# A change to a kernel

A Trainium2 kernel in raw Bass. Each change is traced through the code before it is run; then its result is given, and at the end why.

## The inputs

From the reference program:

~~~python
kernel_name = 'mk_flamingo_gated_d4_seqx_r4_6bbbd5'
~~~

The reference program's inputs, by name, type and shape:

~~~text
x: float32 [8, 256, 256]
ctx_1024: float32 [8, 77, 256]
mask_BxSxS2_bf1: bool [8, 256, 77]
g_xattn: float32 [4]
g_ffn: float32 [4]
L0_xattn_Wq: float32 [256, 256]
L0_xattn_bq: float32 [256]
L0_xattn_Wk: float32 [256, 256]
L0_xattn_bk: float32 [256]
L0_xattn_Wv: float32 [256, 256]
L0_xattn_bv: float32 [256]
L0_xattn_Wo: float32 [256, 256]
L0_xattn_bo: float32 [256]
L0_ffn_router_w: float32 [256, 8]
L0_ffn_router_b: float32 [8]
L0_ffn_sw1: float32 [256, 512]
L0_ffn_sb1: float32 [512]
L0_ffn_sw2: float32 [512, 256]
L0_ffn_sb2: float32 [256]
L0_ffn_rw1: float32 [8, 256, 512]
L0_ffn_rb1: float32 [8, 512]
L0_ffn_rw2: float32 [8, 512, 256]
L0_ffn_rb2: float32 [8, 256]
L1_xattn_Wq: float32 [256, 1024]
L1_xattn_Wkv: float32 [256, 2048]
L1_xattn_Wo: float32 [1024, 256]
L1_xattn_null_kv: float32 [2, 64]
L1_xattn_q_scale: float32 [64]
L1_xattn_k_scale: float32 [64]
L1_xattn_ln_in_g: float32 [256]
L1_xattn_ln_in_b: float32 [256]
L1_xattn_ln_ctx_g: float32 [256]
L1_xattn_ln_ctx_b: float32 [256]
L1_xattn_ln_out_g: float32 [256]
L1_xattn_ln_out_b: float32 [256]
L1_ffn_Wr: float32 [256, 8]
L1_ffn_br: float32 [8]
L1_ffn_W1: float32 [8, 256, 1024]
L1_ffn_b1: float32 [8, 1024]
L1_ffn_W2: float32 [8, 1024, 256]
L1_ffn_b2: float32 [8, 256]
L2_xattn_Wq: float32 [256, 1024]
L2_xattn_bq: float32 [1024]
L2_xattn_Wk: float32 [256, 1024]
L2_xattn_bk: float32 [1024]
L2_xattn_Wv: float32 [256, 1024]
L2_xattn_bv: float32 [1024]
L2_xattn_Wo: float32 [1024, 256]
L2_xattn_bo: float32 [256]
L2_ffn_gate_W: float32 [8, 256]
L2_ffn_gate_b: float32 [8]
L2_ffn_wi_W: float32 [1024, 256]
L2_ffn_wi_b: float32 [1024]
L2_ffn_wo_W: float32 [256, 1024]
L2_ffn_wo_b: float32 [256]
L2_ffn_lora_A: float32 [8, 4, 256]
L2_ffn_lora_B: float32 [8, 1024, 4]
L3_xattn_Wq: float32 [256, 256]
L3_xattn_bq: float32 [256]
L3_xattn_Wk: float32 [256, 256]
L3_xattn_bk: float32 [256]
L3_xattn_Wv: float32 [256, 256]
L3_xattn_bv: float32 [256]
L3_xattn_Wo: float32 [256, 256]
L3_xattn_bo: float32 [256]
L3_ffn_gate_w: float32 [8, 256]
L3_ffn_gate_bias: float32 [8]
L3_ffn_w1: float32 [8, 256, 256]
L3_ffn_w3: float32 [8, 256, 256]
L3_ffn_w2: float32 [8, 256, 256]
L3_ffn_sw1: float32 [512, 256]
L3_ffn_sw3: float32 [512, 256]
L3_ffn_sw2: float32 [256, 512]
~~~

## The kernel

This version passes the check below. Parts that the changes do not touch are left out, as marked.

~~~python
from contextlib import ExitStack
import concourse.bass as bass
import numpy as np
from concourse import mybir
F32 = mybir.dt.float32
# ... lines 6 to 11 stand in the diff
P = 128
NBATCH = 8
SEQ = 256
D = 256
DC = D // P
TOKENS = NBATCH * SEQ
TILES = TOKENS // P
TPB = SEQ // P
CTX = 77
# ... lines 21 to 28 left out
BLOCK = 256
BLOCKS = (2 * TOKENS + 8 * (BLOCK - 1)) // BLOCK
MARKS = 2 * BLOCKS + 1
# ... lines 32 to 47 left out
class Tally:
# ... lines 49 to 55 left out
    def value(self):
        return self.i * self.per + (self.base + self.k)
class Step:
# ... lines 59 to 62 left out
    def did(self, ins):
        self.t.add(ins)
    def then(self, ins):
        self.t.add(ins)
        self.engine.wait_ge(self.t.sem, self.t.value())
# ... lines 68 to 71 left out
def build(nc, dram, out, stages):
    with ExitStack() as whole:
# ... lines 74 to 81 left out
        def resident(name, shape, dt=F32):
            return whole.enter_context(nc.sbuf_tensor(name, shape, dt))
        psum = whole.enter_context(nc.psum_tensor("psum", [P, 8, BANK], F32))
        x = resident("residual", [P, TILES, D])
        ident = resident("identity", [P, P])
        half = resident("half", [P, TILES])
        zero = resident("zero", [P, 1])
        half32 = resident("half32", [P, TPB * HEADS])
        ctxT = resident("ctx_features", [P, DC, NBATCH * CTX])
        g_all = resident("g_all", [P, 8])
        tg = resident("tg", [P, 8])
        rank = resident("ranks", [P, TILES, 8])
        stats = resident("stats", [P, TILES, 6])
        mv = resident("mv", [P, TILES, 2])
        var = resident("var", [P, TILES])
# ... lines 97 to 103 stand in the diff
        homes.update(rows_room(nc, stages))
# ... lines 105 to 111 stand in the diff
            env["slots"] = nc.dram_tensor("slots", (2 * TOKENS + BLOCKS * BLOCK, D), F32, kind="Internal").ap()
        env["context_ready"] = False
        env["out"] = out
# ... lines 115 to 117 left out
        for (_, a), (_, f), following in zip(attentions, expert_layers, [n for kind, n in attentions[1:]] + [None]):
            with ExitStack() as pair:
                front = front_part(env, pair, f)
                with ExitStack() as scope:
                    attention_layer(env, scope, a, front)
                clear_semaphores()
                with ExitStack() as scope:
                    ffn_layer(env, scope, f, following, front)
# ... lines 126 to 136 left out
def shared_room(nc, stages):
    homes = {}
    for kind, n in stages:
# ... lines 140 to 149 left out
        elif cfg.get("routed"):
            hc = UNIT // P // (2 if cfg["act"] == "silu" else 1)
            takes = [[(f"{k}{q}", [P, hc, BLOCK], F32R) for k in ("hidden_h", "hidden_l") for q in range(2)]
                     + [(f"block_rows{q}", [P, BLOCK // P, D], F32) for q in range(2)]
# ... lines 154 to 160 stand in the diff
                     + [("w2h0", [P, UNIT // P, D], F32R)]]
        for rows in takes:
            with ExitStack() as room:
                for k, shape, dt in rows:
                    homes[name, k] = room.enter_context(nc.sbuf_tensor(f"{name}_{k}_home", shape, dt))
    return homes
def rows_room(nc, stages):
    homes = {}
    for kind, n in stages:
        cfg = (ATTN if kind == "a" else FFN)[n]
        with ExitStack() as room:
            homes[cfg["name"], "xT"] = room.enter_context(nc.sbuf_tensor(f"{cfg['name']}_xT_home", [P, DC, TOKENS], F32))
    return homes
# ... lines 174 to 179 left out
def rows_part(env, n, sb, xn, depth, bank, stated):
# ... lines 181 to 184 left out
    xT = env["homes"][name, "xT"]
    banks, places = depth
    sems = {k: env["sem"](f"{name}r_{k}") for k in (
        "loaded", "chain", "var_done", "rooted", "rstd_done", "once", "stats2", "x_normed", "x_turned", "x_out")}
# ... lines 189 to 195 left out
    def variance(dve, k, tiles):
        step = Step(dve, sems["chain"], base=k)
# ... lines 198 to 209 left out
    def invert(dve, k):
        dve.wait_ge(sems["rooted"], k + 1)
        nc.vector.reciprocal(rstd[:], rstd[:]).then_inc(sems["rstd_done"], 1)
    def normalise(dve, k, b):
# ... lines 214 to 216 left out
        for tile in range(b * TPB, (b + 1) * TPB):
            last = nc.vector.tensor_scalar(xn(tile), x[:, tile, :], mv[:, tile, 0:1], rstd[:, tile:tile + 1],
                                           ALU.subtract, ALU.mult)
# ... lines 220 to 278 left out
def context_part(env, n, sb, work, weights_loaded, rows):
    cfg = ATTN[n]
    nc, dram, psum, ident = env["nc"], env["dram"], env["psum"], env["ident"]
    name, hd, keys = cfg["name"], cfg["hd"], cfg["keys"]
    inner = HEADS * hd
    NC = inner // P
    keysT, values = (env["homes"][name, k] for k in ("keysT", "values"))
    own, rope = cfg["l2norm"], cfg["rope"]
    HALF = NBATCH // 2 * CTX
# ... lines 288 to 292 left out
    if own:
# ... lines 294 to 307 left out
        source = ctxnT
    else:
# ... lines 310 to 312 left out
        source = env["ctxT"]
# ... lines 314 to 327 left out
    sems = {k: env["sem"](f"{name}c_{k}") for k in (
        "early_in", "loaded", "null_in", "weights_in", "late_in", "chain", "cleared", "k_ready", "k_out", "v_ready", "v_out",
        "shaped", "bias_scaled", "cstats", "cvar_done", "crstd_done", "ctxn_done", "ctx_turned", "ctx_out", "squares",
        "squared", "rooted", "inverted", "k_normed", "kn_turned", "kn_out")}
# ... lines 332 to 579 left out
    def key_scales(dve):
        step = Step(dve, sems["chain"])
# ... lines 582 to 587 left out
    def narrow_keys(dve):
        step = Step(dve, sems["chain"])
# ... lines 590 to 592 left out
        wide = [P, NC * NBATCH, CTX]
# ... lines 594 to 602 left out
    def own_squares(dve, combine_to, combine_end):
        step = Step(dve, sems["chain"])
# ... lines 605 to 610 left out
        for b in range(NBATCH):
            dve.wait_ge(sems["rooted"], b + 1)
            nc.vector.reciprocal(rn[b % 3][:], rn[b % 3][:]).then_inc(sems["inverted"], 1)
# ... lines 614 to 653 left out
def emit_statistics(nc, dve, source, into, stats_done, var_done, rows=P, tiles=TILES, ready=False):
    stats, mv, var = into["stats"], into["mv"], into["var"]
    if not ready:
        for t in range(tiles):
            last = nc.vector.bn_stats(stats[0:rows, t, :], source[0:rows, t, :])
# ... lines 659 to 661 left out
        last = nc.vector.bn_aggr(mv[0:rows, t, :], stats[0:rows, t, :])
# ... lines 663 to 665 left out
def front_part(env, pair, n):
# ... lines 667 to 673 left out
    gate = env["tg"][:, 4 + n:5 + n]
    def sb(nm, shape, dt=F32):
        return pair.enter_context(nc.sbuf_tensor(f"{name}_{nm}", shape, dt))
    wr, rb = sb("wr", [P, DC, NR]), sb("rb", [P, E])
    logits = sb("logits", [P, TILES, E])
    xT = env["homes"][name, "xT"]
    loads = [(wr[:, :, 0:E + LR], dram[f"{name}_wr"]), (rb[:], dram[f"{name}_rb"].partition_broadcast(P))]
    if LR:
# ... lines 682 to 687 stand in the diff
        f["xn_ring"] = sb("xn", [P, 2, TPB, D])
        f["low_rank"] = sb("low_rank", [P, TILES, NR - E])
        xn = lambda b: f["xn_ring"][:, b % 2]
        HC = UNIT // P
        with ExitStack() as room:
            for s in range(2):
                f[f"w1raw{s}"] = room.enter_context(nc.sbuf_tensor(f"{name}_w1raw{s}", [P, DC, UNIT], F32))
                f[f"w2raw{s}"] = room.enter_context(nc.sbuf_tensor(f"{name}_w2raw{s}", [P, HC, D], F32))
                loads += [(f[f"w1raw{s}"][:], dram[f"{name}_w1"][s]), (f[f"w2raw{s}"][:], dram[f"{name}_w2"][s])]
        with ExitStack() as room:
            f["hl"] = room.enter_context(nc.sbuf_tensor(f"{name}_hl", [P, 2, HC, CHUNK], F32R))
# ... lines 699 to 713 left out
    sems = {k: env["sem"](f"{name}f_{k}") for k in (
        "loaded", "stored", "chain", "var_done", "rstd_done", "normed", "row_gated", "row_added", "turned", "staged",
        "routed", "logits_out")}
    step = {}
# ... lines 718 to 730 left out
    def variance(dve, b):
        chain = step.setdefault("chain", Step(dve, sems["chain"]))
        for tile in range(b * TPB, (b + 1) * TPB):
            last = nc.vector.bn_stats(stats[:, tile, :], x[:, tile, :])
        chain.then(last)
        for tile in range(b * TPB, (b + 1) * TPB):
            last = nc.vector.bn_aggr(mv[:, tile, :], stats[:, tile, :])
        chain.then(last)
# ... lines 739 to 743 left out
    def normalise(dve, b):
# ... lines 745 to 747 left out
        for h in range(TPB):
            tile = b * TPB + h
            last = nc.vector.tensor_scalar(xn(b)[:, h, :], x[:, tile, :], mv[:, tile, 0:1], rstd[:, tile:tile + 1],
                                           ALU.subtract, ALU.mult)
        last.then_inc(sems["normed"], 1)
    def gate_row(pool):
        pool.wait_ge(sems["loaded"], 16 * len(loads))
        nc.gpsimd.tensor_tensor(row[:], row[:], gate.to_broadcast([P, D]), ALU.mult).then_inc(sems["row_gated"], 1)
    def add_row(pool, b):
# ... lines 757 to 759 left out
        nc.gpsimd.tensor_tensor(x[:, tiles(b), :], x[:, tiles(b), :], row[:].unsqueeze(1).to_broadcast([P, TPB, D]),
# ... lines 761 to 782 left out
    def logits_out(dve, b, bank):
# ... lines 784 to 789 left out
        else:
            last = nc.vector.tensor_tensor(logits[:, tiles(b), :], made[:, :, 0:E],
                                           rb[:].unsqueeze(1).to_broadcast([P, TPB, E]), ALU.add)
# ... lines 793 to 795 left out
    f.update(load=load, store=store, variance=variance, power=power, normalise=normalise, turn=turn,
             turned_out=turned_out, route=route, logits_out=logits_out, turned_left=sems["staged"],
             logits_left=sems["logits_out"], gate_row=gate_row if row is not None else None, add_row=add_row)
    return f
def ffn_layer(env, scope, n, following, front):
    cfg = FFN[n]
    nc = env["nc"]
    def sb(name, shape, dt=F32):
        return scope.enter_context(nc.sbuf_tensor(f"{cfg['name']}_{name}", shape, dt))
    routed = cfg.get("routed", False)
    t = dict(front=front, last=following is None)
# ... lines 807 to 813 stand in the diff
        t["xh"], t["xl"] = (env["homes"][cfg["name"], k] for k in ("xh", "xl"))
        t["u3"] = sb("u3", [96, TOKENS], F32R)
    t["work"] = {"ctxnT": sb("spare", [P, DC * NBATCH * CTX])} if following is not None and own_follows(n) else {}
    r_sync, r_vector = (find_rows if routed else choose_low_rank)(env, scope, n, t)
    e_sync, e_gpsimd, e_tensor, e_scalar, e_vector, credits = (routed_experts if routed else experts)(env, scope, n, t)
    tables = (lambda name, shape, dt=F32: sb(f"c_{name}", shape, dt)) if routed else carve(
        front["xn_ring"][:].rearrange("p r t d -> p (r t d)"))
    if following is not None:
        rows = rows_part(env, following, tables, *t["rows_places"](ATTN[following]), t["stated"])
# ... lines 823 to 861 left out
class Choice:
    def __init__(self, env, n, sb, sems, logits):
        nc, E = env["nc"], FFN[n]["experts"]
        self.nc, self.sems, self.logits, self.rank = nc, sems, logits, env["rank"]
        self.a, self.b, self.c, self.oh1, self.oh2 = (sb(nm, [P, TILES, E]) for nm in ("ra", "rexp", "rc", "oh1", "oh2"))
        self.m1, self.m2 = sb("m1", [P, TILES]), sb("m2", [P, TILES])
    def over(self, v):
        return v.unsqueeze(2).to_broadcast([P, TILES, 8])
    def shift(self, dve, step):
        nc = self.nc
        step.then(nc.vector.tensor_reduce(self.m1[:], self.logits[:], AX.X, ALU.max))
        nc.vector.tensor_tensor(self.a[:], self.logits[:], self.over(self.m1[:]), ALU.subtract).then_inc(
            self.sems["shifted"], 1)
    def exponentials(self, act):
        act.wait_ge(self.sems["shifted"], 1)
        self.nc.scalar.activation(self.b[:], self.a[:], ACT.Exp).then_inc(self.sems["exped"], 1)
    def softmax_rows(self, dve, step, dst):
        nc = self.nc
        self.shift(dve, step)
        dve.wait_ge(self.sems["exped"], 1)
        step.then(nc.vector.tensor_reduce(self.m2[:], self.b[:], AX.X, ALU.add))
        step.then(nc.vector.reciprocal(self.m2[:], self.m2[:]))
        step.then(nc.vector.tensor_tensor(dst[:], self.b[:], self.over(self.m2[:]), ALU.mult))
    def first_largest(self, step, dst, values):
        nc = self.nc
        step.then(nc.vector.tensor_reduce(self.m1[:], values[:], AX.X, ALU.max))
        step.then(nc.vector.tensor_tensor(dst[:], values[:], self.over(self.m1[:]), ALU.is_equal))
        step.then(nc.vector.tensor_tensor(dst[:], dst[:], self.rank[:], ALU.mult))
        step.then(nc.vector.tensor_reduce(self.m2[:], dst[:], AX.X, ALU.max))
        step.then(nc.vector.tensor_tensor(dst[:], dst[:], self.over(self.m2[:]), ALU.is_equal))
    def second_largest(self, step, values, spare):
        step.then(self.nc.vector.scalar_tensor_tensor(spare[:], self.oh1[:], -HUGE, values[:], ALU.mult, ALU.add))
        self.first_largest(step, self.oh2, spare)
# ... lines 895 to 908 stand in the diff
    m2 = choose.m2
    thresholds, up_to = sb("thresholds", [P, E, 8]), sb("up_to", [P, E, E])
    block_index = sb("block_index", [P, BLOCKS, E])
    totals, scan, behind = (sb(nm, [P, TILES, E]) for nm in ("totals", "scan", "behind"))
    spread8 = sb("spread8", [P, E, 8])
    used, ends, starts = (sb(nm, [P, E]) for nm in ("used", "ends", "starts"))
# ... lines 915 to 925 stand in the diff
        t["slot_of"], unfilled = sb("slot_of", [P, 2 * BLOCKS], I32), sb("unfilled", [P, 2 * BLOCKS])
    t.update({k: sems[k] for k in ("rows_done", "blocks_done", "table_done", "slots_done")}, exponentials=choose.exponentials)
    def sync(sp):
        for dst, src in consts:
            sp.dma_start(dst, src).then_inc(sems["consts"], 16)
    def choose_two(dve, step):
        if n in (0, 3):
            choose.softmax_rows(dve, step, c)
            values = c
            if n == 3:
                step.then(nc.vector.tensor_tensor(b[:], c[:], rb[:].unsqueeze(1).to_broadcast([P, TILES, E]), ALU.add))
                values = b
        else:
            values = logits
        choose.first_largest(step, oh1, values)
        choose.second_largest(step, values, a)
# ... lines 942 to 958 stand in the diff
        step.then(nc.vector.tensor_copy(totals[:].rearrange("p t e -> p (t e)"),
                                        psum[:, 6, TILES * E:2 * TILES * E]))
        have, other, d = totals, scan, 1
        while d < TILES:
            step.did(nc.vector.tensor_copy(other[:, 0:d, :], have[:, 0:d, :]))
# ... lines 964 to 966 left out
        dve.wait_ge(sems["consts"], 16 * len(consts))
        step.then(nc.vector.tensor_tensor(spread8[:], counts.rearrange("p o e -> p e o").to_broadcast([P, E, 8]),
                                          thresholds[:], ALU.is_gt))
        step.then(nc.vector.tensor_reduce(used[:], spread8[:], AX.X, ALU.add))
        step.then(nc.vector.tensor_tensor(spread8[:], used[:].unsqueeze(1).to_broadcast(wide), up_to[:], ALU.mult))
        step.then(nc.vector.tensor_reduce(ends[:], spread8[:], AX.X, ALU.add))
        step.did(nc.vector.tensor_tensor(starts[:], ends[:], used[:], ALU.subtract))
        step.then(nc.vector.tensor_tensor(other[:], have[:], totals[:], ALU.subtract))
        step.then(nc.vector.tensor_tensor(other[:], other[:], psum[:, 6, 0:TILES * E].rearrange(
            "p (t e) -> p t e", e=E), ALU.add))
        step.then(nc.vector.scalar_tensor_tensor(other[:], starts[:].unsqueeze(1).to_broadcast(pairs), float(BLOCK),
                                                 other[:], ALU.mult, ALU.add))
        first = totals
        step.then(nc.vector.tensor_tensor(first[:], oh1[:], oh2[:], ALU.subtract))
# ... lines 981 to 988 stand in the diff
        nc.vector.tensor_scalar(t["block_expert"][:], expert_f[:], float(E - 1), None, ALU.min).then_inc(
            sems["blocks_done"], 1)
# ... lines 991 to 1006 stand in the diff
            some = slice(q * 8, q * 8 + 8)
            nc.vector.tensor_tensor(same_row[:, some, :], low_row[:, some].unsqueeze(2).to_broadcast([P, 8, P]),
# ... lines 1009 to 1018 stand in the diff
        step.then(nc.vector.tensor_scalar(wrapped[:], source[:], float(TOKENS), -float(TOKENS), ALU.is_ge, ALU.mult))
        nc.vector.tensor_tensor(t["token_of"][:], source[:], wrapped[:], ALU.add).then_inc(sems["table_done"], 1)
        if direct:
            step.then(nc.vector.tensor_tensor(unfilled[:], unfilled[:], env["pads"][:], ALU.mult))
            nc.vector.tensor_tensor(t["slot_of"][:], source[:], unfilled[:], ALU.add).then_inc(sems["slots_done"], 1)
    def vector(dve):
        step = Step(dve, sems["chain"])
# ... lines 1026 to 1031 stand in the diff
        if own_follows(n):
            t["ahead"]["normalise_start"](dve)
        decode_rows(dve, step)
    def count_chosen(pe):
        pe.wait_ge(sems["chosen"], 1)
        choice = oh1[:].rearrange("p t e -> p (t e)")
        nc.tensor.matmul(psum[:, 6, 0:TILES * E], before[:], choice, start=True, stop=True)
        nc.tensor.matmul(psum[:, 6, TILES * E:2 * TILES * E], ones[:], choice, start=True,
# ... lines 1040 to 1049 stand in the diff
    return sync, vector
def choose_low_rank(env, scope, n, t):
    cfg = FFN[n]
    nc = env["nc"]
    name, E = cfg["name"], cfg["experts"]
    def sb(nm, shape, dt=F32):
        return scope.enter_context(nc.sbuf_tensor(f"{name}_{nm}_sb", shape, dt))
    sems = {k: env["sem"](f"{name}_{k}") for k in ("chain", "shifted", "exped", "masked")}
    choose = Choice(env, n, sb, sems, t["front"]["logits"])
    um = t["um"] = sb("um", [P, TILES, 96])
    t.update(exponentials=choose.exponentials, masked=sems["masked"])
    def sync(sp):
        pass
    def vector(dve):
        step = Step(dve, sems["chain"])
        choose.softmax_rows(dve, step, choose.c)
        choose.first_largest(step, choose.oh1, choose.c)
        with_r = [P, TILES, E, cfg["lora"]]
        LR = E * cfg["lora"]
        for q in range(3):
            third = lambda v: v[:, :, q * LR:(q + 1) * LR].rearrange("p t (e r) -> p t e r", r=cfg["lora"])
            last = nc.vector.tensor_tensor(third(um), third(t["front"]["low_rank"]),
                                           choose.oh1[:].unsqueeze(3).to_broadcast(with_r), ALU.mult)
        last.then_inc(sems["masked"], 1)
    return sync, vector
def experts(env, scope, n, t):
    cfg = FFN[n]
    nc, dram, psum, x, ident, front = env["nc"], env["dram"], env["psum"], env["x"], env["ident"], t["front"]
    name, U = cfg["name"], cfg["units"]
    HC = UNIT // P
    xT, xh, xl, u3 = front["xT"], t["xh"], t["xl"], t["u3"]
    gate = env["tg"][:, 4 + n:5 + n]
    def sb(nm, shape, dt=F32):
        return scope.enter_context(nc.sbuf_tensor(f"{name}_{nm}_sb", shape, dt))
    home = lambda k: env["homes"][name, k]
    w1raw, w2raw = ([front[f"{k}raw{u}"] for u in range(U)] for k in ("w1", "w2"))
# ... lines 1086 to 1089 left out
    hh, hl = sb("hh", [P, 2, HC, CHUNK], F32R), front["hl"]
# ... lines 1091 to 1094 left out
    sems = {k: env["sem"](f"{name}x_{k}") for k in (
        "bias_in", "lora_in", "x_high", "x_low", "w1_high", "w1_low", "w2_high", "w2_low", "lora_high", "lora_low",
        "u_turned", "u_high", "u_low", "hidden", "product", "activated", "lowered", "added", "stated")}
# ... lines 1098 to 1200 left out
    def vector(dve):
        def low(out, whole, part, sem):
            nc.vector.tensor_tensor(out, whole, part.bitcast(F32), ALU.subtract).then_inc(sems[sem], 1)
# ... lines 1204 to 1255 left out
    t.update(operands_left=operands_left, banks_left=banks_left, stated=stated, rows_places=rows_places,
             slots_left=lambda sp: None)
# ... lines 1258 to 1265 left out
def routed_experts(env, scope, n, t):
    cfg = FFN[n]
    nc, dram, psum, x, ident = env["nc"], env["dram"], env["psum"], env["x"], env["ident"]
# ... lines 1269 to 1281 left out
    gate, zero = env["tg"][:, 4 + n:5 + n], env["zero"][:]
    BT = BLOCK // P
    DEPTH = 4 // per_expert
    ROWS_IN = 16 * BT
    own, direct = own_follows(n), t["direct"]
# ... lines 1287 to 1289 left out
    def sb(nm, shape, dt=F32):
        return scope.enter_context(nc.sbuf_tensor(f"{name}_{nm}_sb", shape, dt))
# ... lines 1292 to 1314 left out
            return (lambda tile: t["xn_all"][:, tile, :]), (4, None), lambda b: psum[:, b % 4, :]
# ... lines 1316 to 1328 left out
    sems = {k: env["sem"](f"{name}x_{k}") for k in (
        ["stated", "output_stored", *(f"row_in{s}" for s in range(DEPTH)), "turned", "turned_out", "hidden_out", "multiplied", "result_out",
         "combined", "silu_out", "rows_in0", "hid_ready", "w1_high", "w1_low", "w2_high", "w2_low",
         "block_low", "rounded", "lowered", "rows_in1", "stored0", "stored1"]
        + [f"{kind}_in{k}" for k in range(DEPTH * per_expert) for kind in "wb"] + [f"gathered{k}" for k in range(RING)])}
# ... lines 1334 to 1375 left out
    def sync(sp):
# ... lines 1377 to 1380 left out
        def weights(b, s, freed):
            expert = sp.value_load(t["block_expert"][0:1, bass.ds(b, 1)], min_val=0, max_val=cfg["experts"] - 1)
            units = [expert * per_expert + u for u in range(per_expert)]
            for u, unit in enumerate(units):
# ... lines 1385 to 1388 left out
                if freed and direct and not silu and u == per_expert - 1:
# ... lines 1390 to 1392 left out
        def biases(what, s):
            expert, units = what
            if b2_row:
                sp.dma_start(b2_row[s][:], dram[f"{name}_b2"][bass.ds(expert, 1), :].to_broadcast([P, D])).then_inc(
# ... lines 1397 to 1406 left out
        def body(b, i, s, ahead):
            what = weights(b + DEPTH, s, True) if ahead >= DEPTH else None
            if not direct:
# ... lines 1410 to 1415 left out
        if direct:
            for s in range(2):
                sp.wait_ge(sems[f"stored{s}"], 16 * BT * len(range(s, BLOCKS, 2)))
# ... lines 1419 to 1425 left out
    def slots_left(sp):
        for j in range(RING if direct else 2 * NBATCH, 2 * NBATCH):
# ... lines 1428 to 1430 left out
    def store_output(sp):
        for b in range(NBATCH):
            sp.wait_ge(sems["combined"], (b + 1) * 2 * TPB)
            if shared:
                sp.wait_ge(sems["result_out"], R0 + BLOCKS + max(0, b + 1 - len(HEAD)) + RESULT0)
            sp.dma_start(env["out"][b].rearrange("(h p) d -> p h d", p=P), x[:, batch_tiles(b), :]).then_inc(
                sems["output_stored"], 16)
# ... lines 1438 to 1443 stand in the diff
        def gather(b):
            if b >= 2:
                pool.wait_ge(sems["turned"], b - 1)
            for h in range(BT):
                column = t["token_of"][:, b * BT + h:b * BT + h + 1]
                nc.gpsimd.indirect_dma_start(block_rows[b % 2][:, h, :], None, xs,
                                             bass.IndirectOffsetOnAxis(ap=column, axis=0)).then_inc(
                                                 sems[f"rows_in{b % 2}"], 16)
        def scatter(b):
            pool.wait_ge(sems["result_out"], b + (R0 + 1 + RESULT0))
            for h in range(BT):
                column = t["slot_of"][:, b * BT + h:b * BT + h + 1]
                nc.gpsimd.indirect_dma_start(slots, bass.IndirectOffsetOnAxis(ap=column, axis=0),
                                             result[b % 2][:, h, :], None).then_inc(sems[f"stored{b % 2}"], 16)
        if direct:
            for b in range(4):
                gather(b)
            pool.wait_ge(t["slots_done"], 1)
            for b in range(BLOCKS):
                if b + 4 < BLOCKS:
# ... lines 1464 to 1469 left out
        for b in range(BLOCKS):
            gather(b)
        for s in range(2):
            pool.wait_ge(sems[f"stored{s}"], STORED0 + 16 * len(range(s, BLOCKS, 2)))
        rows = t["ahead"]["rows"] if t["ahead"] and t["ahead"]["between"] else None
# ... lines 1475 to 1629 left out
    def beside(dve, place):
# ... lines 1631 to 1653 left out
    def vector(dve):
# ... lines 1655 to 1658 left out
        def low(out, whole, part, sem):
            nc.vector.tensor_tensor(out[:], whole[:], part[:].bitcast(F32), ALU.subtract).then_inc(sems[sem], 1)
        def split_block(b, s):
            dve.wait_ge(sems["turned_out"], b + 1 + 2)
            nc.vector.tensor_tensor(block_l[s][:], turn_ps(s), block_h[s][:].bitcast(F32), ALU.subtract).then_inc(
# ... lines 1664 to 1729 left out
        if shared:
            dve.wait_ge(sems["result_out"], R0 + BLOCKS + RESULT0)
        combined = 0
        for k, b in enumerate(TAIL if silu else []):
            v0 = U0 + BLOCKS * per_expert + k * shared
            for u in range(shared):
                gated(dve, v0 + u, (v0 + u) % 2)
                if u == 0 and k:
                    dve.wait_ge(sems["result_out"], R0 + BLOCKS + k + RESULT0)
# ... lines 1739 to 1745 left out
        if silu:
            dve.wait_ge(sems["result_out"], R0 + BLOCKS + len(TAIL) + RESULT0)
            for j in range(combined, 2 * TILES):
                combine(j)
        for k, b in enumerate([] if silu else TAIL):
            shared_block(b, U0 + BLOCKS * per_expert + k * shared)
            if k:
                dve.wait_ge(sems["result_out"], R0 + BLOCKS + k + 1 + RESULT0)
# ... lines 1754 to 1762 left out
                ahead["rows"]["variance"](dve, j // 4 - 1, batch_tiles(j // 4 - 1))
# ... lines 1764 to 1778 left out
            ahead["rows"]["variance"](dve, NBATCH - 1, batch_tiles(NBATCH - 1))
            for b in range(NBATCH - 2, NBATCH):
                ahead["rows"]["normalise"](dve, b, b)
    UNITS, RESULTS = BLOCKS * per_expert + (len(HEAD) + len(TAIL)) * shared, BLOCKS + len(HEAD) + len(TAIL)
    def operands_left(engine):
        engine.wait_ge(sems["multiplied"], UNITS + MULTIPLIED0)
    def banks_left(pe):
        pe.wait_ge(sems["hidden_out"], UNITS * OUT + HIDDEN0)
        pe.wait_ge(sems["result_out"], RESULTS + RESULT0)
        pe.wait_ge(sems["block_low"], BLOCKS + 2)
    t.update(operands_left=operands_left, banks_left=banks_left, stated=stated, rows_places=rows_places,
             slots_left=slots_left)
# ... lines 1791 to 1800 left out
def attention_layer(env, scope, n, front):
# ... lines 1802 to 1805 left out
    NC = inner // P
    per_chunk = P // hd
    def sb(nm, shape, dt=F32):
        return scope.enter_context(nc.sbuf_tensor(f"{name}_{nm}_sb", shape, dt))
    t = dict(inner=inner, NC=NC, per_chunk=per_chunk)
    t["keysT"], t["values"], t["xT"] = (env["homes"][name, k] for k in ("keysT", "values", "xT"))
    t.update(query_weights(env, n))
    if not env["context_ready"]:
        with ExitStack() as part:
            first_rows_and_keys(env, part, n)
    with ExitStack() as part:
        attend(env, part, n, t, front)
def first_rows_and_keys(env, scope, n):
    nc, dram, psum, x, g_all = env["nc"], env["dram"], env["psum"], env["x"], env["g_all"]
    name = ATTN[n]["name"]
    half_way = NBATCH // 2
    def sb(name_, shape, dt=F32):
        return scope.enter_context(nc.sbuf_tensor(f"{name}_{name_}", shape, dt))
# ... lines 1824 to 1831 stand in the diff
    here = context_part(env, n, sb, {}, True, rows)
    weights = context_weights(env, n)
    batch_tiles = lambda b: slice(b * TPB, (b + 1) * TPB)
    with nc.Block() as block:
        @block.sync
        def _(sp):
# ... lines 1838 to 1848 left out
            sp.dma_start(before[:], dram["before"]).then_inc(sems["tables_in"], 16)
            sp.dma_start(ones[:], dram["ones"]).then_inc(sems["tables_in"], 16)
# ... lines 1851 to 1863 left out
        def _(pe):
# ... lines 1865 to 1877 left out
            nc.tensor.matmul(psum[:, 2, 0:P], ones[:], before[:], start=True, stop=True)
            nc.tensor.matmul(psum[:, 2, P:P + 1], before[:], ones[:, 0:1], start=True, stop=True).then_inc(
                sems["iota_made"], 1)
        @block.scalar
        def _(act):
# ... lines 1883 to 1888 left out
            nc.scalar.activation(counting[:], psum[:, 2, 0:P + 1], ACT.Copy).then_inc(sems["iota_out"], 1)
        @block.vector
        def _(dve):
# ... lines 1892 to 1902 left out
            step = Step(dve, sems["chain"])
            dve.wait_ge(sems["iota_out"], 1)
            step.did(nc.vector.tensor_scalar(marks[:], counting[:, 0:MARKS], float(P), None, ALU.mult))
# ... lines 1906 to 1913 stand in the diff
    name, hd, keys, inner, NC = cfg["name"], cfg["hd"], cfg["keys"], t["inner"], t["NC"]
    xT, keysT, values = t["xT"], t["keysT"], t["values"]
    rope, own, mask = cfg["rope"], cfg["l2norm"], cfg["mask"]
    small = hd == 16
    gate = tg[:, n:n + 1]
    HALF = HEADS // 2
# ... lines 1920 to 1925 left out
    def sb(nm, shape, dt=F32):
        return scope.enter_context(nc.sbuf_tensor(f"{name}_{nm}_sb", shape, dt))
# ... lines 1928 to 1930 left out
    shifted = None if own else [sb(f"shifted{i}", [P, HALF, keys]) for i in range(2)]
# ... lines 1932 to 1966 left out
    sems = {k: env["sem"](f"{name}l_{k}") for k in (
        "loaded", "made", "q_ready", "q_out", "q_done", "sq_ready", "sq_copied", "sq_turned", "sq_out", "q_inverted",
        "scored", "s_free", "chain", "shift", "exped", "probs", "turned", "pt_out", "multiplied", "att_out",
# ... lines 1970 to 2028 left out
    left_by = {"q": sems["q_out"], "square": sems["sq_copied"], "square_turned": sems["sq_out"], "values": sems["att_out"],
               "output": sems["y_out"], "rows": front["turned_left"], "logits": front["logits_left"]}
    def spare(kind, k):
        return psum[:, 6 + place[kind, k] % 2, :]
    def take_spare(pe, kind, k):
        before = place[kind, k] - 2
        if before >= 0:
            pe.wait_ge(left_by[uses[before][0]], uses[before][1] + 1)
# ... lines 2037 to 2040 left out
    NB_ = 2
    split = lambda v: v[:].rearrange("p (b h) k -> p b h k", b=NB_)
    wide = [P, NB_, HALF // NB_, keys]
    each = lambda v: v.rearrange("p (b h) -> p b h", b=NB_).unsqueeze(3).to_broadcast(wide)
    with nc.Block() as block:
# ... lines 2046 to 2172 left out
        def _(act):
# ... lines 2174 to 2196 left out
            def exps(g):
                act.wait_ge(sems["shift"], g + 1)
# ... lines 2199 to 2208 left out
                last.then_inc(sems["exped"], 1)
# ... lines 2210 to 2253 left out
        def add_row(pool, b):
# ... lines 2255 to 2257 left out
            nc.gpsimd.tensor_tensor(x[:, where, :], x[:, where, :],
                                    added_row[:].unsqueeze(1).to_broadcast([P, TPB, D]), ALU.add).then_inc(
# ... lines 2260 to 2270 left out
        if small:
            @block.gpsimd
            def _(pool):
                def shift(g):
                    pool.wait_ge(sems["topped"], g + 1)
                    dst = split(shifted[g % 2])
                    nc.gpsimd.tensor_tensor(dst, dst, each(top[g % 2][:]), ALU.subtract).then_inc(sems["shift"], 1)
# ... lines 2278 to 2281 left out
                for g in range(GROUPS + 2 * STEPS):
# ... lines 2283 to 2296 left out
                    nc.gpsimd.tensor_copy(inv_of[h % 2][:, tile, :, :],
                                          inv[g % 2][:].unsqueeze(2).to_broadcast([P, HALF, hd])).then_inc(
                                              sems["inv_spread"], 1)
        if own:
            def add_normed(pool, b):
# ... lines 2302 to 2307 left out
                nc.gpsimd.tensor_tensor(y_all[:, tiles, :], y_all[:, tiles, :],
                                        gain[:].unsqueeze(1).to_broadcast([P, TPB, D]), ALU.mult).then_inc(
# ... lines 2310 to 2315 left out
            def _(pool):
# ... lines 2317 to 2322 left out
                for h in range(2 * NBATCH):
# ... lines 2324 to 2326 left out
                    if h >= 2:
                        pool.wait_ge(sems["exped"], (h - 1) * TPB)
# ... lines 2329 to 2337 left out
        def _(dve):
            step = Step(dve, sems["chain"])
            def soft(g):
# ... lines 2341 to 2344 left out
                if g >= 2:
                    dve.wait_ge(sems["exped"], g - 1)
                if own:
# ... lines 2348 to 2350 left out
                    nc.vector.scalar_tensor_tensor(mx[:], mx[:], -1.0, qrn[hf][:, tile, :], ALU.mult, ALU.mult).then_inc(
                        sems["shift"], 1)
                    return
                dst, source = split(shifted[g % 2]), s4
                if mask:
# ... lines 2356 to 2359 left out
                    source = dst
                    nc.vector.tensor_tensor(dst, s4, row.unsqueeze(1).unsqueeze(1).to_broadcast(wide), op).then_inc(
# ... lines 2362 to 2368 left out
                nc.vector.tensor_tensor(dst, source, each(mx[:]), ALU.subtract).then_inc(sems["shift"], 1)
            def norm(g):
# ... lines 2371 to 2373 left out
                dve.wait_ge(sems["exped"], g + 1)
                step.then(nc.vector.tensor_reduce(total[:], p[:], AX.X, ALU.add))
                if small:
                    if g >= 2:
                        dve.wait_ge(sems["inv_spread"], g - 1)
                    nc.vector.reciprocal(inv[g % 2][:], total[:]).then_inc(sems["probs"], 1)
# ... lines 2380 to 2444 left out
            nc.vector.tensor_scalar(added_row[:], out_rows[:, 1, :] if own else bo[:], gate, None, ALU.mult).then_inc(
# ... lines 2446 to 2558 left out
def kernel(**inputs):
# ... lines 2560 to 2563 left out
    for name, v in layout(inputs).items():
        arrays[f"in_{name}"] = v
        dram[name] = nc.dram_tensor(f"in_{name}", v.shape, mybir.dt.from_np(v.dtype), kind="ExternalInput").ap()
# ... lines 2567 to 2569 left out
~~~

## The check

Each version is built for the chip and then run in the instruction-level simulator with its race detector on. The run must end, and the outputs must be finite and agree with the reference within bounds. A version can fail by a data race, a semaphore race, a deadlock, NaN or inf, wrong values, a read of memory that it has not written, or a refusal by the build. The simulator fills memory that was never written with NaN and refuses most reads of bytes that still belong to an earlier tile.

## Change 1, to the kernel above

~~~diff
--- before.py
+++ after.py
@@ -6,6 +6,7 @@
 F32R = mybir.dt.float32r
 U8 = mybir.dt.uint8
 I32 = mybir.dt.int32
+BF16 = mybir.dt.bfloat16
 ACT = mybir.ActivationFunctionType
 ALU = mybir.AluOpType
 AX = mybir.AxisListType
@@ -97,7 +98,7 @@
         rstd = resident("rstd", [P, TILES])
         before, ones = resident("before", [P, P]), resident("ones", [P, P])
         counting, marks = resident("counting", [P, P + 1]), resident("marks", [P, MARKS])
-        codes, pads = resident("codes", [P, 2 * TILES]), resident("pads", [P, 2 * BLOCKS])
+        position, pads = resident("position", [P, 1]), resident("pads", [P, 2 * BLOCKS])
         context_w = resident("context_w", [P, 4 * DC * D * 2])
         homes = shared_room(nc, stages)
         resident("arena", [P, ARENA])
@@ -105,7 +106,7 @@
         resident("rows_room", [P, DC * TOKENS])
         env = dict(nc=nc, context_w=context_w, homes=homes, dram=dram, sem=sem, psum=psum, x=x, ident=ident, half=half, zero=zero, half32=half32, ctxT=ctxT, tg=tg,
                    rank=rank, stats=stats, mv=mv, var=var, rstd=rstd, before=before, ones=ones, counting=counting,
-                   marks=marks, codes=codes, pads=pads)
+                   marks=marks, position=position, pads=pads)
         if any(kind == "f" and FFN[n].get("routed") for kind, n in stages):
             env["normed_x"] = nc.dram_tensor("normed_x", (TOKENS, D), F32, kind="Internal").ap()
             env["sorted_y"] = nc.dram_tensor("sorted_y", (BLOCKS * BLOCK, D), F32, kind="Internal").ap()
@@ -154,7 +155,7 @@
                      + [(f"w1{k}{q}", [P, DC, UNIT], F32R) for k in "hl" for q in range(2)]
                      + [(f"w2{k}{q}", [P, hc, D], F32R) for k in "hl" for q in range(2)],
                      ([("ctx", [CTX, NBATCH, D], F32)] if own_follows(n) else [])
-                     + [("at_least", [P, 2 * TILES, MARKS], F32)]]
+                     + [("coded", [P, 2 * TILES, 2, 2 * BLOCKS], BF16)]]
         else:
             takes = [[(k, [P, DC, TOKENS], F32R) for k in ("xh", "xl")]
                      + [(f"w1{k}{q}", [P, DC, UNIT], F32R) for k in "hl" for q in range(2)]
@@ -682,6 +683,9 @@
         loads += [(wr[:, :, E + q * LR:E + (q + 1) * LR], dram[f"{name}_wr"][:, :, E:E + LR]) for q in (1, 2)]
     f = dict(logits=logits, rb=rb, xT=xT)
     if routed:
+        with ExitStack() as room:
+            f["same_row"] = room.enter_context(nc.sbuf_tensor(f"{name}_same_row", [P, 2 * TILES, P], BF16))
+            f["in_column"] = room.enter_context(nc.sbuf_tensor(f"{name}_in_column", [P, 2 * TILES, 2 * BLOCKS], BF16))
         f["xn_all"] = sb("xn_all", [P, TILES, D])
         xn = lambda b: f["xn_all"][:, b * TPB:(b + 1) * TPB, :]
     else:
@@ -807,7 +811,7 @@
     if routed:
         t["xn_all"] = front["xn_all"]
         t["gates"] = sb("gates", [P, TILES, cfg["experts"]])
-        t["rows"] = sb("rows", [P, 2 * TILES], I32) if n != 1 else None
+        t["rows"] = sb("rows", [P, 2 * TILES], I32)
         t["chosen_gates"] = sb("chosen_gates", [P, 2, TILES])
         t["block_expert"] = sb("block_expert", [P, BLOCKS], I32)
     else:
@@ -895,14 +899,14 @@
 def find_rows(env, scope, n, t):
     cfg = FFN[n]
     nc, dram, psum, tg = env["nc"], env["dram"], env["psum"], env["tg"]
-    before, ones, counting, marks, codes = (env[k] for k in ("before", "ones", "counting", "marks", "codes"))
+    before, ones, counting, marks, position = (env[k] for k in ("before", "ones", "counting", "marks", "position"))
     name, E = cfg["name"], cfg["experts"]
     gate = tg[:, 4 + n:5 + n]
     gates, logits, rb = t["gates"], t["front"]["logits"], t["front"]["rb"]
     def sb(nm, shape, dt=F32):
         return scope.enter_context(nc.sbuf_tensor(f"{name}_{nm}_sb", shape, dt))
     sems = {k: env["sem"](f"{name}_{k}") for k in (
-        "consts", "chain", "shifted", "exped", "coded", "same", "summed", "table_done", "slots_done", "chosen", "counted",
+        "consts", "chain", "shifted", "exped", "placed", "coded", "tiled", "same", "summed", "table_done", "slots_done", "chosen", "counted",
         "rows_done", "blocks_done")}
     choose = Choice(env, n, sb, sems, logits)
     a, b, c, oh1, oh2 = choose.a, choose.b, choose.c, choose.oh1, choose.oh2
@@ -915,11 +919,11 @@
     past = sb("past", [P, BLOCKS, E])
     expert_f, rows_f = sb("expert_f", [P, BLOCKS]), sb("rows_f", [P, 2, TILES])
     consts = [(thresholds[:], dram["thresholds"]), (up_to[:], dram["up_to"]), (block_index[:], dram["block_index"])]
-    low_row = sb("low_row", [P, 2 * TILES])
-    reached, sums = sb("reached", [P, 2 * TILES]), sb("sums", [P, MARKS])
+    low_row, column = sb("low_row", [P, 2 * TILES], I32), sb("column", [P, 2 * TILES], I32)
+    sums = sb("sums", [P, 4 * BLOCKS])
     source, wrapped = sb("source", [P, 2 * BLOCKS]), sb("wrapped", [P, 2 * BLOCKS])
-    at_least = env["homes"][name, "at_least"]
-    same_row = t["xn_all"][:].rearrange("p t d -> p (t d)").rearrange("p (j r) -> p j r", r=P)
+    coded, same_row, in_column = env["homes"][name, "coded"], t["front"]["same_row"], t["front"]["in_column"]
+    wide = [P, 2 * TILES, 2 * BLOCKS]
     t["token_of"] = sb("token_of", [P, 2 * BLOCKS], I32)
     direct = t["direct"] = n == 1
     if direct:
@@ -942,17 +946,18 @@
         nc.vector.tensor_tensor(oh1[:], oh1[:], oh2[:], ALU.add).then_inc(sems["chosen"], 1)
         dve.wait_ge(sems["chosen"], 1)
         t["beside"](dve, "chosen")
-        if n == 1:
-            choose.shift(dve, step)
-            dve.wait_ge(sems["exped"], 1)
-            step.then(nc.vector.tensor_tensor(c[:], b[:], oh1[:], ALU.mult))
-            step.then(nc.vector.tensor_reduce(m2[:], c[:], AX.X, ALU.add))
-            step.then(nc.vector.reciprocal(m2[:], m2[:]))
-            step.then(nc.vector.tensor_tensor(a[:], c[:], choose.over(m2[:]), ALU.mult))
-        else:
+        if n != 1:
             step.then(nc.vector.tensor_tensor(a[:], c[:], oh1[:], ALU.mult))
+            step.did(nc.vector.tensor_scalar(gates[:], a[:], gate, None, ALU.mult))
+        t["beside"](dve, "gates")
+    def chosen_softmax(dve, step):
+        choose.shift(dve, step)
+        dve.wait_ge(sems["exped"], 1)
+        step.then(nc.vector.tensor_tensor(c[:], b[:], oh1[:], ALU.mult))
+        step.then(nc.vector.tensor_reduce(m2[:], c[:], AX.X, ALU.add))
+        step.then(nc.vector.reciprocal(m2[:], m2[:]))
+        step.then(nc.vector.tensor_tensor(a[:], c[:], choose.over(m2[:]), ALU.mult))
         step.did(nc.vector.tensor_scalar(gates[:], a[:], gate, None, ALU.mult))
-        t["beside"](dve, "gates")
     def place_rows(dve, step):
         pairs, wide = [P, TILES, E], [P, E, E]
         dve.wait_ge(sems["counted"], 1)
@@ -981,8 +986,7 @@
         for k, choice in enumerate((first, oh2)):
             step.then(nc.vector.tensor_tensor(have[:], other[:], choice[:], ALU.mult))
             step.then(nc.vector.tensor_reduce(rows_f[:, k, :], have[:], AX.X, ALU.add))
-        if not direct:
-            nc.vector.tensor_copy(t["rows"][:], rows_f[:].rearrange("p k t -> p (k t)")).then_inc(sems["rows_done"], 1)
+        nc.vector.tensor_copy(t["rows"][:], rows_f[:].rearrange("p k t -> p (k t)")).then_inc(sems["rows_done"], 1)
         step.then(nc.vector.tensor_tensor(past[:], block_index[:], ends[:].unsqueeze(1).to_broadcast([P, BLOCKS, E]),
                                           ALU.is_ge))
         step.then(nc.vector.tensor_reduce(expert_f[:], past[:], AX.X, ALU.add))
@@ -991,16 +995,16 @@
         t["beside"](dve, "rows")
         return first, have
     def invert_rows(dve, step):
-        wide = [P, 2 * TILES, MARKS]
-        rows = rows_f[:].rearrange("p k t -> p (k t)")
-        step.then(nc.vector.tensor_tensor(at_least[:], rows.unsqueeze(2).to_broadcast(wide),
-                                          marks[:].unsqueeze(1).to_broadcast(wide), ALU.is_ge))
-        step.then(nc.vector.tensor_reduce(reached[:], at_least[:], AX.X, ALU.add))
-        step.did(nc.vector.scalar_tensor_tensor(low_row[:], reached[:], -float(P), rows, ALU.mult, ALU.add))
-        nc.vector.tensor_tensor(at_least[:], at_least[:], codes[:].unsqueeze(2).to_broadcast(wide), ALU.mult).then_inc(
+        dve.wait_ge(sems["rows_done"], 1)
+        step.did(nc.vector.tensor_scalar(low_row[:], t["rows"][:], P - 1, None, ALU.bitwise_and))
+        step.then(nc.vector.tensor_scalar(column[:], t["rows"][:], 7, None, ALU.arith_shift_right))
+        nc.vector.tensor_tensor(in_column[:], column[:].unsqueeze(2).to_broadcast(wide),
+                                counting[:, 0:2 * BLOCKS].unsqueeze(1).to_broadcast(wide), ALU.is_equal).then_inc(
+                                    sems["placed"], 1)
+        dve.wait_ge(sems["placed"], 1)
+        nc.vector.tensor_scalar(coded[:, :, 0, :], in_column[:], position[:], None, ALU.mult).then_inc(
             sems["coded"], 1)
         t["beside"](dve, "reached")
-        dve.wait_ge(sems["chain"], step.t.value())
         for q in range(4):
             if q == 2:
                 t["beside"](dve, "half_same")
@@ -1009,10 +1013,16 @@
                                     counting[:, 0:P].unsqueeze(1).to_broadcast([P, 8, P]), ALU.is_equal).then_inc(
                                         sems["same"], 1)
         t["beside"](dve, "same")
+    def code_tiles(pool):
+        pool.wait_ge(sems["placed"], 1)
+        nc.gpsimd.tensor_tensor(coded[:, :, 1, :], in_column[:],
+                                marks[:, 0:2 * TILES].unsqueeze(2).to_broadcast(wide), ALU.mult).then_inc(
+                                    sems["tiled"], 1)
+    t["code_tiles"] = code_tiles
     def decode_rows(dve, step):
         dve.wait_ge(sems["summed"], 1)
-        step.then(nc.vector.tensor_copy(sums[:], psum[:, 7, 0:MARKS]))
-        step.then(nc.vector.tensor_tensor(source[:], sums[:, 0:MARKS - 1], sums[:, 1:MARKS], ALU.subtract))
+        step.then(nc.vector.tensor_copy(sums[:], psum[:, 7, 0:4 * BLOCKS]))
+        step.then(nc.vector.tensor_tensor(source[:], sums[:, 0:2 * BLOCKS], sums[:, 2 * BLOCKS:], ALU.add))
         if direct:
             step.did(nc.vector.tensor_scalar(unfilled[:], source[:], 0.0, None, ALU.is_equal))
         step.then(nc.vector.tensor_scalar(source[:], source[:], -1.0, 0.0, ALU.add, ALU.max))
@@ -1026,6 +1036,8 @@
         choose_two(dve, step)
         first, spare = place_rows(dve, step)
         invert_rows(dve, step)
+        if n == 1:
+            chosen_softmax(dve, step)
         for k, choice in enumerate((first, oh2)):
             step.then(nc.vector.tensor_tensor(spare[:], gates[:], choice[:], ALU.mult))
             step.then(nc.vector.tensor_reduce(t["chosen_gates"][:, k, :], spare[:], AX.X, ALU.add))
@@ -1040,10 +1052,12 @@
                          stop=True).then_inc(sems["counted"], 1)
     def sum_codes(pe):
         pe.wait_ge(sems["coded"], 1)
+        pe.wait_ge(sems["tiled"], 1)
         for j in range(2 * TILES):
             if j % 8 == 0:
                 pe.wait_ge(sems["same"], j // 8 + 1)
-            last = nc.tensor.matmul(psum[:, 7, 0:MARKS], same_row[:, j, :], at_least[:, j, :], start=(j == 0),
+            last = nc.tensor.matmul(psum[:, 7, 0:4 * BLOCKS], same_row[:, j, :],
+                                    coded[:, j, :, :].rearrange("p a m -> p (a m)"), start=(j == 0),
                                     stop=(j == 2 * TILES - 1))
         last.then_inc(sems["summed"], 1)
     t.update(count_chosen=count_chosen, sum_codes=sum_codes)
@@ -1438,6 +1452,7 @@
         sp.wait_ge(sems["output_stored"], 16 * NBATCH)
     t["store_output"] = store_output
     def gpsimd(pool):
+        t["code_tiles"](pool)
         if own:
             t["ahead"]["normalise_power"](pool)
         pool.wait_ge(t["table_done"], 1)
@@ -1824,8 +1839,7 @@
     sems = {k: env["sem"](f"{name}s_{k}") for k in ("stated", "tables_in", "iota_made", "iota_out", "chain", "ctx_in", "wk_in", "wv_in", "ident_in", "rank_in",
                                                     "gates_in", "made", "tanhed")}
     x_in = [env["sem"](f"{name}s_x_in{b}") for b in range(NBATCH)]
-    before, ones, counting, marks, codes = (env[k] for k in ("before", "ones", "counting", "marks", "codes"))
-    position = sb("position", [P, 1])
+    before, ones, counting, marks, position = (env[k] for k in ("before", "ones", "counting", "marks", "position"))
     xn = sb("xn", [P, TILES, D])
     rows = rows_part(env, n, sb, lambda tile: xn[:, tile, :], (2, None), lambda b: psum[:, b % 2, :],
                      lambda dve, tiles: dve.wait_ge(sems["stated"], tiles))
@@ -1906,8 +1920,6 @@
             step.then(nc.vector.tensor_scalar(position[:], counting[:, P:P + 1], 1.0, None, ALU.add))
             step.then(nc.vector.tensor_scalar(env["pads"][:], marks[:, 0:2 * BLOCKS], float(2 * TOKENS - 1), position[:],
                                               ALU.add, ALU.add))
-            step.then(nc.vector.tensor_scalar(codes[:], counting[:, 0:2 * TILES], float(P), position[:], ALU.mult, ALU.add))
-            step.then(nc.vector.tensor_scalar(counting[:, 0:P], counting[:, 0:P], -float(P), None, ALU.add))
 def attend(env, scope, n, t, front):
     cfg = ATTN[n]
     nc, dram, psum, x, ident, tg = env["nc"], env["dram"], env["psum"], env["x"], env["ident"], env["tg"]
~~~

### Trace

1. Hunks in order.
 - A `BF16` name is added.
 - Resident `codes` becomes resident `position` [P,1], and `env` follows.
 - Home `at_least` (F32 [P,32,47]) becomes `coded` (BF16 [P,32,2,46]).
 - `front_part` gets `same_row` and `in_column` in a closed room, under `xn_all`.
 - `rows` exists for n = 1 too.
 - `find_rows` gets semaphores `placed` and `tiled`, I32 `low_row` and `column`, and `sums` of 92 columns.
 - `choose_two` loses the n = 1 softmax, which becomes `chosen_softmax`.
 - `rows_done` is raised for every n.
 - `invert_rows` is rewritten with bit operations.
 - `code_tiles` runs on GpSimd.
 - `decode_rows` adds two halves.
 - `vector` calls `chosen_softmax` late.
 - `sum_codes` waits `tiled` and multiplies BF16 operands.
 - `gpsimd` begins with `code_tiles`.
 - The setup drops `codes` and the shift of `counting`.

2. Constants. BLOCKS = (4096 + 8·255)//256 = 6136//256 = 23, so 2·BLOCKS = 46, MARKS = 47 and 4·BLOCKS = 92. The matmul output of 92 fp32 is 368 bytes, inside bank 7.

3. Do the new codes equal the old ones? The old code was j·128 + p + 1. Now half 0 holds `position` = p+1 (1 to 128) and half 1 holds `marks[:, j]` = 128·j (0 to 3968). Each fits BF16: up to 128 is eight significant bits, and 128·j with j ≤ 31 has five. One nonzero per slot enters the sum, so for j = 0, p = 0 the result is 1, for j = 31, p = 127 it is 128 + 3968 = 4096, and an unfilled slot gives 0. `decode_rows` then subtracts 1. The values agree.

4. Does removing the shift of `counting` break the row match? The old low row was row − 128·(floor(row/128)+1), in −128..−1. The new one is `P - 1` masked, in 0..127, against unshifted `counting[:, 0:P]`. Row 300 gives 44 and column 2; both comparisons match. `position` is written through the env name before `pads` uses it, and it is now resident, so the later layers still hold it.

5. Are the rewritten operands ordered and legal? `dve.wait_ge(sems["rows_done"], 1)` covers `t["rows"]`. `low_row` is `did`, `column` is `then`, and the latter waits for the tally including both, which replaces the removed `dve.wait_ge(sems["chain"], ...)`. `in_column` raises `placed`; DVE and GpSimd each wait for it. `position[:]` is a [P,1] scalar operand. GpSimd touches only SBUF. The bitwise ops take integer tensors and integer immediates; the Trainium skill states that bit-vector mode passes raw patterns exactly.

6. Do DVE and GpSimd collide in `coded`? They write `[:, :, 0, :]` and `[:, :, 1, :]`, alternate runs of 92 bytes, disjoint. PE waits `coded`, `tiled` and the four `same` values, at j = 0, 8, 16, 24. Bytes per partition: `coded` is 5888 against 6016 for `at_least`, so its home does not grow.

7. The overlay: `same_row` is 32·128·2 = 8192 bytes and `in_column` 2944, together 11136, below the 16384 of `xn_all`. The old `same_row` lay over all of `xn_all`. `in_column` is written somewhat earlier than the old first write there, ahead of `t["beside"](dve, "reached")`; the store of `xn_all` belongs to the front, traced in left-out lines, so that ordering cannot be read here.

8. Can `code_tiles` at the head of the GpSimd stream block? It needs only `placed`, which DVE raises before `normalise_start`. No printed DVE wait ahead of it depends on GpSimd.

9. Late softmax: ScalarE's `exponentials` waits `shifted`, now raised after all the `beside` calls. Could a `beside` wait for ScalarE work queued behind `exponentials`? The body of `beside` and the ScalarE stream are left out, so this stays open.

10. Inside `chosen_softmax`, are the operands ordered? `shift` ends with `shifted`, and `exped` gates `b`. The product to `c`, the reduce and reciprocal of `m2`, and the product to `a` are each `then`. The last line is `step.did(nc.vector.tensor_scalar(gates[:], a[:], gate, None, ALU.mult))`. `did` only executes `self.t.add(ins)`; no wait follows.

11. What reads `gates` next? In `vector`, directly after `chosen_softmax(dve, step)`, the loop's first trip issues `step.then(nc.vector.tensor_tensor(spare[:], gates[:], choice[:], ALU.mult))`. `then` waits after its own instruction, not before it. So for n = 1 the DVE multiply reads all 16·8 values of `gates` right behind the multiply that writes them, with no semaphore between.

12. Did the old order cover this? The old `did` on `gates` sat in `choose_two`, followed by the waits of `place_rows` (`counted`, then several `then` calls whose tally included that instruction). For n ≠ 1 this still holds. For n = 1 the moved block left those waits behind, and none of the lines between step 10 and step 11 is hidden.

13. Does one queue close it? On VectorE the Trainium skill warns that the pipeline DRAIN does not make a same-engine read-after-write safe, having measured stale reads between consecutive ops without a semaphore. The kernel itself waits on `placed` for exactly such a pair. The wait of the second trip comes too late for trip k = 0.

14. Weighing. The unordered write and read of `gates` in the n = 1 layer is certain on every schedule, and a race detector meets it as soon as that layer's routing runs. The possible hang of step 9 rests on unseen lines, and the arithmetic is right. The forecast is a data race on `gates`.

Verdict before the run: it fails with a data race (chance of passing: 6 in 100).

### Result

The version failed with a data race.

~~~text
RaceCondition: Single-core race (core 0)
READ(f1_gates) without proper synchronization with prior op WRITE(f1_gates) which is DVE instruction #1053, but this READ is only synchronized with DVE instructions through #1052.
Prior Instruction I-11006 : DVE TensorScalarPtr wait:S[f1_chain]>=42 out=[dt.float32@f1_gates_set:[[128, 128], [1, 128]]] in=[dt.float32@f1_ra_sb_set:[[128, 128], [1, 128]], dt.float32@tg_set+5:[[8, 128], [1, 1]]] op0=AluOpType.mult reverse0=False op1=AluOpType.bypass reverse1=False apply_transpose=False is_tensor_scalar_addr=False is_scalar_tensor_tensor=False is_tensor_tensor_scan=False negate_second_output=False  update:S[f1_chain]++1
Current Instruction I-11007 : DVE TensorTensor out=[dt.float32@f1_behind_sb_set:[[128, 128], [1, 128]]] in=[dt.float32@f1_gates_set:[[128, 128], [1, 128]], dt.float32@f1_totals_sb_set:[[128, 128], [1, 128]]] op=AluOpType.mult  update:S[f1_chain]++1
~~~

## Trying a fix

Steps 10 and 11 found it: the `did` that ends `chosen_softmax` is prior I-11006, DVE #1053, writing `f1_gates`. Its `wait:S[f1_chain]>=42` orders only its input. Current I-11007, the first loop trip, is synchronized through #1052 and reads all 128 gates. A `then` supplies the missing wait.

~~~diff
--- before.py
+++ after.py
@@ -958,5 +958,5 @@
         step.then(nc.vector.reciprocal(m2[:], m2[:]))
         step.then(nc.vector.tensor_tensor(a[:], c[:], choose.over(m2[:]), ALU.mult))
-        step.did(nc.vector.tensor_scalar(gates[:], a[:], gate, None, ALU.mult))
+        step.then(nc.vector.tensor_scalar(gates[:], a[:], gate, None, ALU.mult))
     def place_rows(dve, step):
         pairs, wide = [P, TILES, E], [P, E, E]
~~~

`then` adds the same single increment and then waits for the tally that includes it, so the first trip reads finished `gates`. Counts and space stay equal, and the wait depends only on DVE's own instruction. The run reached the gates of f1, so `exped` did arrive there. What remains is a fault hidden behind this one: the overlay under `xn_all`, or later layers, whose surrounding lines are left out. The printed operands look ordered, so a pass is likely. Chance of passing: 88 in 100.

The patched version passed the check.

The run confirms that the one changed line closes the race and that no other fault shows under the check, the late softmax and the overlay included; it was not run on a chip. The patch cures the fault: the wait now stands between the write of `gates` and its first reader. It gives up only the back-to-back issue of those two instructions and keeps every part of the change.

## Why change 1 failed

The deciding rule is in the Trainium skill: VectorE's drain does not make a same-engine read-after-write safe. Before the change, the waits of the `then` calls in `place_rows`, whose tally included the `did`, protected the read. The `counted` wait alone would not, since PE starts from `chosen`, which is raised before `gates` is written.

The skill's measured stale cases are a per-partition scalar and a tile's tail, not a full 128-column reread, so the ordering is unsafe by rule, but stale values in this pair on a chip are not run.

The trace in hindsight. The forecast of the trace was right, by the true cause: steps 10 to 12 hold and decide the case.

Steps 7 and 9 rested on left-out lines and said so. The patched version keeps that overlay and that late softmax, so neither doubt fails the check; on a chip both are not run. The recounts of 23 blocks, 92 columns, 5888 against 6016 bytes and 11136 below 16384 hold.

To carry over. When a block whose last instruction is only counted (`did`) is moved later, check that a wait including that count still stands before the next reader, even on the same VectorE queue, since a `then` on the reader waits only after the read.
